# A change to a kernel

A Trainium2 kernel in Tile. Each change is traced through the code before it is run; then its result is given, and at the end why.

## The inputs

From the reference program:

~~~python
kernel_name = 'mk_xattn_ffn_d4_seqx_r8_cc85b9'
~~~

The reference program's inputs, by name, type and shape:

~~~text
x: float32 [32, 64, 128]
ctx_1024: float32 [32, 64, 128]
mask_Bx1xSxS2_ik0: int32 [32, 1, 64, 64]
L0_ffn_w1: float32 [512, 128]
L0_ffn_conv_w: float32 [512, 1, 3]
L0_ffn_conv_b: float32 [512]
L0_ffn_w2: float32 [128, 512]
L1_xattn_Wk: float32 [128, 128]
L1_xattn_Wq: float32 [128, 128]
L1_xattn_Wv: float32 [128, 128]
L1_xattn_Wu: float32 [128, 128]
L1_xattn_bu: float32 [128]
L1_ffn_Wg: float32 [128, 8]
L1_ffn_bg: float32 [8]
L1_ffn_W1: float32 [8, 128, 512]
L1_ffn_b1: float32 [8, 512]
L1_ffn_W2: float32 [8, 512, 128]
L1_ffn_b2: float32 [8, 128]
L2_xattn_Wq: float32 [16, 128, 8]
L2_xattn_Wk: float32 [16, 128, 8]
L2_xattn_Wv: float32 [16, 128, 8]
L2_xattn_Wo: float32 [128, 128]
L2_xattn_bo: float32 [128]
L2_ffn_phi: float32 [128, 64, 32]
L2_ffn_W: float32 [64, 128, 128]
L2_ffn_b: float32 [64, 128]
L3_xattn_Wq: float32 [128, 128]
L3_xattn_bq: float32 [128]
L3_xattn_Wk: float32 [128, 128]
L3_xattn_bk: float32 [128]
L3_xattn_Wv: float32 [128, 128]
L3_xattn_bv: float32 [128]
L3_xattn_Wo: float32 [128, 128]
L3_xattn_bo: float32 [128]
L3_ffn_proj_w: float32 [6, 128]
L3_ffn_anchors: float32 [6, 6]
L3_ffn_routing_temp: float32 []
L3_ffn_w1: float32 [6, 128, 64]
L3_ffn_w2: float32 [6, 64, 128]
~~~

## The kernel

This version passes the check below. Parts that the changes do not touch are left out, as marked.

~~~python
from contextlib import ExitStack
import concourse.bass as bass
import concourse.tile as tile
from concourse import mybir
from concourse._compat import with_exitstack
F32 = mybir.dt.float32
BF16 = mybir.dt.bfloat16
I32 = mybir.dt.int32
U32 = mybir.dt.uint32
AF = mybir.ActivationFunctionType
ALU = mybir.AluOpType
AX = mybir.AxisListType
P = 128
B, S, D = 32, 64, 128
NT = B * S // P
NG = 4
TG = NT // NG
# ... lines 18 to 24 left out
def _bc(ap, axis, n):
    u = ap.unsqueeze(axis)
    shape = list(u.shape)
    shape[axis] = n
    return u.to_broadcast(shape)
@with_exitstack
def tile_layers(ctx: ExitStack, tc: tile.TileContext, io, out):
    nc = tc.nc
    keep = ctx.enter_context(tc.tile_pool(name="keep", bufs=1, reuse_waits="tile"))
    small = ctx.enter_context(tc.tile_pool(name="small", bufs=4, reuse_waits="tile"))
# ... lines 35 to 37 left out
    pools = [
        ps_stack.enter_context(tc.tile_pool(name=n, bufs=k, space=bass.MemoryType.PSUM, reuse_waits="tile"))
# ... lines 40 to 47 left out
    def in_order(start, engine=mybir.EngineType.PE):
        ins = [i for i in nc.cur_bb.bb.instructions[start:] if i.engine == engine]
        for prev, i in zip(ins, ins[1:]):
            tc.add_manual_dep(
                i,
                prev.name,
                mybir.DependencyInfo(mybir.DependencyClass.NoSync, mybir.DependencyReason.DATA),
                reason="in order",
            )
    X = [keep.tile([P, TG, D], F32, name=f"X{g}") for g in range(NG)]
    x_rows = io["x"].rearrange("(g t p) d -> g p t d", t=TG, p=P)
# ... lines 59 to 62 left out
    nc.sync.dma_start(con, io["con"])
    nc.scalar.dma_start(X[2], x_rows[2])
    nc.sync.dma_start(X[3], x_rows[3])
    for g in range(NG):
        nc.sync.dma_start(ctxT[:, g * 512 : (g + 1) * 512], io["ctxT"][:, g * 512 : (g + 1) * 512])
# ... lines 68 to 74 left out
    def rsqrt(v, n, name):
        gi = small.tile([P, n], I32, tag="rs_i", name=f"{name}_i")
        nc.vector.tensor_scalar(gi, v.bitcast(I32), 1, None, ALU.logical_shift_right)
        gj = small.tile([P, n], I32, tag="rs_j", name=f"{name}_j")
        nc.vector.tensor_scalar(gj, gi, -1.0, float(0x5F3759DF), ALU.mult, ALU.add)
        y = gj.bitcast(F32)
        for k in range(3):
            t = small.tile([P, n], F32, tag="rs_t", name=f"{name}_t{k}")
            nc.vector.tensor_tensor(t, y, y, ALU.mult)
            u = small.tile([P, n], F32, tag="rs_u", name=f"{name}_u{k}")
            nc.vector.scalar_tensor_tensor(u, t, -0.5, v, ALU.mult, ALU.mult)
            z = small.tile([P, n], F32, tag="rs_y", name=f"{name}_y{k}")
# ... lines 87 to 89 left out
    def norm(g, name, scalar=False):
        st = small.tile([P, TG, 6], F32, tag="ln_s", name=f"{name}_s{g}")
        mv = small.tile([P, TG, 2], F32, tag="ln_m", name=f"{name}_m{g}")
# ... lines 93 to 96 left out
        v = small.tile([P, TG], F32, tag="ln_v", name=f"{name}_v{g}")
# ... lines 98 to 100 left out
        if scalar:
            shift = small.tile([P, TG], F32, tag="ln_b", name=f"{name}_b{g}")
            nc.vector.scalar_tensor_tensor(shift, mv[:, :, 0], -1.0, r, ALU.mult, ALU.mult)
            for t in range(TG):
                nc.scalar.activation(
                    xl[:, t, :], X[g][:, t, :], AF.Identity, bias=shift[:, t : t + 1], scale=r[:, t : t + 1]
                )
            return xl
        for t in range(TG):
            nc.vector.tensor_scalar(
                xl[:, t, :], X[g][:, t, :], mv[:, t, 0:1], r[:, t : t + 1], ALU.subtract, ALU.mult
            )
        return xl
    def transposed(tiles, name):
        ps = bank(f"{name}_T")
        for t, a in enumerate(tiles):
            nc.tensor.transpose(ps[:, t * P : (t + 1) * P], a, ident)
        return ps
    def norm_T(g, name, xl=None):
        if xl is None:
            xl = norm(g, name)
        ps = transposed([xl[:, t, :] for t in range(TG)], f"{name}{g}")
        xT = keep.tile([P, 512], F32, tag=f"xT{g}", name=f"{name}_xT{g}")
        nc.scalar.copy(xT, ps)
        return xl, xT
    def add_to(g, ps):
        nc.vector.tensor_tensor(
            X[g].rearrange("p t d -> p (t d)"), X[g].rearrange("p t d -> p (t d)"), ps, ALU.add
        )
    def row_to_partitions(ps, cols):
        for t in range(TG):
            nc.tensor.matmul(
                ps[:, t * P : (t + 1) * P],
                cols[:, t : t + 1].to_broadcast([P, P]),
                ident,
                start=True,
                stop=True,
            )
    f0_stack = ctx.enter_context(ExitStack())
    f0 = f0_stack.enter_context(tc.tile_pool(name="f0p", bufs=1, side="right", reuse_waits="tile"))
    l1_stack = ctx.enter_context(ExitStack())
    l1p = l1_stack.enter_context(tc.tile_pool(name="l1p", bufs=1, side="right", reuse_waits="tile"))
    kb1 = [l1p.tile([P, 8, 4, S], F32, name=f"kb1_{k}") for k in range(2)]
    vb1 = l1p.tile([P, B, 4, 2, 17], F32, name="vb1")
    k_dram = [dram.tile([P, 8, S], F32, name=f"k_dram{g}") for g in range(NG)]
    v_dram = [dram.tile([P, 8, S], F32, name=f"v_dram{g}") for g in range(NG)]
    q_dram = [dram.tile([P, 8, S], F32, name=f"q_dram{g}") for g in range(NG)]
    half1 = {}
    def l1_load(dst, src):
        for h in range(8):
            eng = nc.gpsimd if h % 2 else nc.sync
            eng.dma_start(
                dst(h, slice(h * 16, h * 16 + 16)), src.rearrange("(b k) h m -> h k b m", k=16)[h]
            )
# ... lines 155 to 162 stand in the diff
                ps[:, q * 256 : (q + 1) * 256], cq[:, q], wat[:, 1:3, :], start=True, stop=True
            )
        psv = ps.rearrange("p (q w h u) -> p w q h u", q=4, w=2, h=8)
        ks = pool.tile([P, 8, 4, 16], F32, tag="l1_ks", name=f"ks{g}", bufs=1)
        nc.scalar.copy(ks, psv[:, 0].rearrange("p q h u -> p h q u"))
        vs = pool.tile([P, 8, 16, 4], F32, tag="l1_vs", name=f"vs{g}", bufs=1)
        nc.scalar.copy(vs, psv[:, 1].rearrange("p q h u -> p h u q"))
        nc.sync.dma_start(k_dram[g], ks.rearrange("p h q u -> p h (q u)"))
        nc.sync.dma_start(v_dram[g], vs.rearrange("p h u q -> p h (u q)"))
        ps = transposed(
            [ks[:, 2 * a : 2 * a + 2].rearrange("p h q u -> p (h q u)") for a in range(4)], f"kv{g}"
        )
        psv = ps.rearrange("p (a b k) -> p a b k", a=4, b=8)
        for h in range(2):
            half = slice(h * 64, h * 64 + 64)
            nc.scalar.copy(
                vb1[half, g * 8 : g * 8 + 8, :, h, :16].rearrange("p b a k -> p a b k"), psv[half]
            )
    def l1_scores(p, qs):
        sc = banks2(f"s1_{p}")
        for t2 in range(2):
            for h in range(2):
                for b2 in range(2):
                    half = slice(h * 64, h * 64 + 64)
                    b = 4 * (p % 2) + 2 * t2 + b2
                    pe_at[0] = nc.tensor.matmul(
                        sc[b2 * 64 : b2 * 64 + 64, h * 512 + t2 * 256 : h * 512 + t2 * 256 + 256],
                        qs[half, b, :],
                        kb1[p // 2 % 2][half, b].rearrange("p h m -> p (h m)"),
                        start=True,
                        stop=True,
                    )
        return sc.rearrange("p (n m) -> p n m", m=S)
    def l1_turn(eT, e, h, name):
        ef = e.rearrange("p n m -> p (n m)")
        ps = transposed([ef[:, (4 * h + k) * P : (4 * h + k + 1) * P] for k in range(4)], name)
        nc.scalar.copy(eT[:, h].rearrange("p t a r -> p (t a r)"), ps)
    def l1_values(ps, i, eT):
        t2 = i % 2
        for hp in range(4):
            for b2 in range(2):
                nc.tensor.matmul(
                    ps[b2 * 64 : b2 * 64 + 64, t2 * 136 + hp * 34 : t2 * 136 + (hp + 1) * 34],
                    eT[:, hp // 2, t2, hp % 2, b2 * 64 : b2 * 64 + 64],
                    vb1[:, 2 * i + b2, hp].rearrange("p h k -> p (h k)"),
                    start=True,
                    stop=True,
                )
    def second_steps(pool):
        vt, sc_, e_, eT_, po_, o_ = {}, {}, {}, {}, {}, {}
        def load(g):
            vt[g] = pool.tile([P, 8, S], F32, tag="l1_vt", name=f"vt{g}")
            l1_load(lambda h, at: vt[g][at], v_dram[g])
            load_keys1(g)
        def scores(p):
            sc_[p] = l1_scores(p, vt[p // 2])
        def softmax(p):
            sv = sc_.pop(p)
            e = e_[p] = pool.tile([P, 16, S], F32, tag="l1_ve", name=f"ve{p}", bufs=2)
            mx = small.tile([P, 16], F32, tag="sm_x", name=f"vx{p}")
            nc.vector.tensor_reduce(mx, sv, AX.X, ALU.max)
            nc.scalar.copy(e, sv)
            nc.gpsimd.tensor_tensor(e, e, _bc(mx, 2, S), ALU.subtract)
            nc.scalar.activation(e, e, AF.Exp, scale=0.25)
        def turn(i):
            p, h = divmod(i, 2)
            if h == 0:
                eT_[p] = pool.tile([P, 2, 2, 2, P], F32, tag="l1_veT", name=f"veT{p}", bufs=1)
            l1_turn(eT_[p], e_[p], h, f"vt{p}_{h}")
        def values(i):
            p, t2 = divmod(i, 2)
# ... lines 234 to 249 stand in the diff
            nc.scalar.copy(oT, ps)
            ps = bank(f"vp{g}_o")
            for t in range(TG):
                nc.tensor.matmul(
                    ps[:, t * D : (t + 1) * D],
                    oT[:, t * P : (t + 1) * P],
                    wat[:, 3, :],
                    start=True,
                    stop=True,
                )
            a = half1[g] = keep.tile([P, TG, D], F32, tag=f"xT{g}", name=f"half1_{g}")
            nc.scalar.copy(a.rearrange("p t d -> p (t d)"), ps)
            nc.gpsimd.tensor_tensor(a, a, _bc(rows[:, R_BU : R_BU + D], 1, TG), ALU.add)
        def rest(p):
            for h in range(2):
# ... lines 265 to 273 stand in the diff
        at = 1 + 4 * (ly - 1)
        cT = ctxT[:, g * 512 : (g + 1) * 512]
        ps = bank(f"a{ly}k{g}")
        nc.tensor.matmul(ps, wat[:, at, :], cT, start=True, stop=True)
        ks = pool.tile([P, 512], F32, tag="ks16", name=f"a{ly}kT{g}")
        if ly == 2:
            nc.scalar.copy(ks, ps)
        else:
            nc.scalar.activation(ks, ps, AF.Identity, bias=vec[:, V_BK : V_BK + 1])
        nc.scalar.dma_start(kd[ly, g], ks)
        for q in range(2):
            ps = bank(f"a{ly}v{g}_{q}")
            for b in range(4):
                c = (4 * q + b) * S
                for h in range(2):
                    nc.tensor.matmul(
                        ps[h * 64 : h * 64 + 64, b * D : (b + 1) * D],
                        cT[:, c : c + S],
                        wat[:, at + 1, :],
                        start=True,
                        stop=True,
                    )
            psv = ps.rearrange("p (b a h k) -> p b a h k", b=4, a=8, h=2)
            for h in range(2):
                half = slice(h * 64, h * 64 + 64)
                nc.scalar.copy(vb[half, 4 * q : 4 * q + 4, :, h, :8], psv[half, :, :, h, :])
        nc.scalar.dma_start(vd[ly, g], vb.rearrange("p b a h k -> p (b a h k)"))
    identb = f0.tile([P, P], BF16, name="identb0")
    onesb = f0.tile([P, P], BF16, name="onesb")
    round_c = f0.tile([P, 1], F32, name="round_c")
    w1k = f0.tile([P, 3, 512], F32, name="w1k")
    cb3 = f0.tile([3, 512], BF16, name="cb3")
    w2q = f0.tile([P, 512], BF16, name="w2q")
    def mean_abs(name, pool):
        w = pool.tile([P, 512], F32, tag="w_f", name=f"{name}_f")
        nc.sync.dma_start(w, io[name])
        s = f0.tile([P, 1], F32, name=f"{name}_s")
        nc.vector.tensor_reduce(s, w, AX.X, ALU.add, apply_absolute_value=True)
        ps = bank(f"{name}_p")
        nc.tensor.matmul(ps[:, :1], ones, s, start=True, stop=True)
        return w, ps
    def quantised(name, w, ps, q):
        m = f0.tile([P, 1], F32, name=f"{name}_m")
        nc.vector.tensor_scalar(m, ps[:, :1], 1.0 / 65536, EPS_Q, ALU.mult, ALU.max)
        sc = f0.tile([P, 1], F32, name=f"{name}_sc")
        nc.vector.reciprocal(sc, m)
        step = f0.tile([P, 1], F32, name=f"{name}_st")
        nc.vector.reciprocal(step, sc)
        nc.vector.tensor_scalar(w, w, sc, ROUND, ALU.mult, ALU.add)
        nc.vector.tensor_scalar(w, w, -ROUND, 1.0, ALU.add, ALU.min)
        nc.vector.tensor_scalar(q if q is not None else w, w, -1.0, None, ALU.max)
        return w, step
    def conv0(pool, w1):
        cw = pool.tile([P, 3, 512], F32, tag="cw", name="cw", bufs=1)
        nc.sync.dma_start(
            cw.rearrange("p k f -> p (k f)"), io["conv"][:, : 3 * 512].to_broadcast([P, 3 * 512])
        )
        nc.gpsimd.tensor_tensor(w1k, cw, _bc(w1, 1, 3), ALU.mult)
        cb = pool.tile([1, 512], F32, name="cb", bufs=1)
        nc.sync.dma_start(cb, io["conv"][:, 3 * 512 :])
        for k in range(3):
            part = pool.tile([1, 512], BF16, name=f"cb_{k}", bufs=1)
            nc.scalar.copy(part, cb)
            nc.scalar.dma_start(cb3[k : k + 1, :], part)
            if k < 2:
                nc.gpsimd.tensor_tensor(cb, cb, part, ALU.subtract)
    def scales(am, name):
        m = small.tile([P, TG], F32, tag="q_m", name=f"{name}_m")
        nc.vector.tensor_scalar(m, am, EPS_Q, None, ALU.max)
        rc = small.tile([P, TG], F32, tag="q_r", name=f"{name}_r")
        nc.vector.reciprocal(rc, m)
        s = small.tile([P, TG], F32, tag="q_s", name=f"{name}_s")
        nc.vector.tensor_scalar(s, rc, 127.0, None, ALU.mult)
        inv = small.tile([P, TG], F32, tag="q_i", name=f"{name}_i")
        nc.vector.reciprocal(inv, s)
        return s, inv
    def token_scales(g):
        xl = norm(g, "n1")
        am = small.tile([P, TG], F32, tag="q_a", name=f"am{g}")
        nc.vector.tensor_reduce(am, xl, AX.X, ALU.max, apply_absolute_value=True)
        s1, inv1 = scales(am, f"q1_{g}")
        st1 = small.tile([P, TG], F32, tag="q_w", name=f"st1_{g}")
        nc.vector.tensor_scalar(st1, inv1, step1, None, ALU.mult)
        return xl, s1, st1
    with tc.tile_pool(name="dtw", bufs=1, reuse_waits="tile") as dp:
        db_stack = ExitStack()
        db = db_stack.enter_context(tc.tile_pool(name="dtwb", bufs=2, reuse_waits="tile"))
        cx = dp.tile([P, NT, D], F32, name="cx")
        c_rows = io["ctx"].rearrange("(g t p) d -> g p t d", t=TG, p=P)
        for g in range(NG):
            nc.sync.dma_start(cx[:, g * TG : (g + 1) * TG, :], c_rows[g])
        cost = dp.tile([B, S + 1, S + 1], F32, name="cost")
        nc.gpsimd.memset(cost[:, 0, :], BIG)
        nc.gpsimd.memset(cost[:, :, 0:1], BIG)
        nc.gpsimd.memset(cost[:, 0, 0:1], 0.0)
        rw = dp.tile([P, 16, S], F32, name="rw")
        nc.sync.dma_start(rw.rearrange("p i j -> p (i j)"), io["rw"].to_broadcast([P, 16 * S]))
        pblk = dp.tile([P, NT, P], F32, name="pblk")
        nc.gpsimd.memset(pblk, 0.0)
        nc.sync.dma_start(wat, io["wat"].rearrange("p (w e) -> p w e", e=D))
        nc.sync.dma_start(rows, io["rows"].to_broadcast([P, R_END]))
        nc.sync.dma_start(vec, io["vec"])
        nc.gpsimd.memset(onesb, 1.0)
        nc.gpsimd.memset(round_c, ROUND)
        nc.scalar.activation(round_c, round_c, AF.Sqrt)
        nc.gpsimd.memset(round_c, ROUND)
        dist = dp.tile([B, S, S], F32, tag="bij", name="dist")
        d_dram = dram.tile([B, S, S], F32, name="d_dram")
        d2ps = [bank(f"d2_{h}") for h in range(2)]
        for g in range(NG):
            h, q = divmod(g, 2)
            psv = d2ps[h].rearrange("p (t j) -> p t j", j=S)
            xl = norm(g, "n0", scalar=True)
            pt = transposed([xl[:, t, :] for t in range(TG)], f"n0{g}")
            xm = db.tile([P, 512], F32, tag="xm", name=f"xm{g}")
            nc.scalar.activation(xm, pt, AF.Copy, scale=-2.0)
            xsq = db.tile([P, 512], F32, tag="xsq", name=f"xsq{g}")
            nc.scalar.activation(xsq, pt, AF.Square)
            csq = db.tile([P, 512], F32, tag="csq", name=f"csq{g}")
            nc.scalar.activation(csq, ctxT[:, g * 512 : (g + 1) * 512], AF.Square)
            for r in range(2):
                nc.tensor.matmul(
                    psv[r * 64 : r * 64 + 64, q * TG : (q + 1) * TG, :],
                    ones[:, :64],
                    xsq.rearrange("p (t r j) -> p t r j", r=2, j=S)[:, :, r, :],
                    start=True,
                    stop=False,
                )
            for b in range(8):
                r, t = b % 2, b // 2
                at = (g * 8 + b) * S
                dst = psv[r * 64 : r * 64 + 64, q * TG + t, :]
                nc.tensor.matmul(
                    dst, ctxT[:, at : at + S], xm[:, b * S : (b + 1) * S], start=False, stop=False
                )
                nc.tensor.matmul(
                    dst, csq[:, b * S : (b + 1) * S], ones[:, :S], start=False, stop=b >= 6
                )
        start = len(nc.cur_bb.bb.instructions)
        for h in range(2):
            ps = d2ps[h]
            d2 = db.tile([P, 512], F32, tag="d2", name=f"d2s{h}")
            nc.vector.tensor_scalar(d2, ps, 0.0, None, ALU.max)
            sq = db.tile([P, 512], F32, tag="sq", name=f"sq{h}")
            nc.scalar.activation(sq, d2, AF.Sqrt)
            gi = db.tile([P, 512], I32, tag="gi", name=f"gi{h}")
            nc.vector.tensor_scalar(gi, d2.bitcast(I32), 1, None, ALU.logical_shift_right)
            nc.vector.tensor_scalar(gi, gi, -1.0, float(0x5F3759DF), ALU.mult, ALU.add)
            er = db.tile([P, 512], F32, tag="er", name=f"er{h}")
            nc.scalar.activation(er, sq, AF.Square)
            nc.vector.tensor_tensor(er, er, d2, ALU.subtract)
            nc.vector.tensor_tensor(er, er, gi.bitcast(F32), ALU.mult)
            nc.vector.scalar_tensor_tensor(sq, er, -0.5, sq, ALU.mult, ALU.add)
            for r in range(2):
                nc.sync.dma_start(
                    d_dram[16 * h : 16 * h + 16].rearrange("(t r) i j -> r i t j", r=2)[r],
                    sq[r * 64 : r * 64 + 64, :].rearrange("p (t j) -> p t j", j=S),
                )
# ... lines 432 to 442 stand in the diff
            nc.gpsimd.memset(kb, 0.0)
# ... lines 444 to 454 stand in the diff
        part = dp.tile([P, 17, S + 1], F32, name="part")
        for i in range(S):
            up = small.tile([B, S], F32, tag="dtw_m", name=f"up{i}")
            nc.vector.tensor_tensor(up, cost[:, i, 1:], cost[:, i, :S], ALU.min)
            nc.vector.tensor_tensor_scan(
                cost[:, i + 1, 1:], up, dist[:, i, :], BIG, ALU.min, ALU.add
            )
# ... lines 462 to 469 stand in the diff
        nc.vector.tensor_tensor(stp, cd, cu, ALU.min)
        nc.vector.tensor_tensor(stp, stp, cl, ALU.is_le)
        go = dp.tile([P, 16, S], F32, tag="tb", name="go")
        nc.vector.tensor_tensor(go, cd, cu, ALU.is_le)
        nc.vector.scalar_tensor_tensor(go, go, -0.75, rw, ALU.mult, ALU.add)
        nc.vector.tensor_tensor(go, go, stp, ALU.mult)
        gof = go.rearrange("p i j -> p (i j)")
        stf = stp.rearrange("p i j -> p (i j)")
        nc.vector.tensor_tensor_scan(stf, gof, gof, 0.0, ALU.max, ALU.max)
        nc.gpsimd.memset(go[:, :, 0:1], 0.0)
        nc.vector.tensor_tensor(go[:, :, 1:], stp[:, :, 1:], stp[:, :, : S - 1], ALU.subtract)
# ... lines 481 to 491 stand in the diff
        for i in range(S - 1, 0, -1):
            junk = small.tile([B, S], F32, tag="dtw_m", name=f"jk{i}")
            nc.vector.scalar_tensor_tensor(
# ... lines 495 to 503 stand in the diff
                nc.tensor.matmul(
                    ps[r * 64 : r * 64 + 64, k * NT : (k + 1) * NT],
                    at[:, k : k + S],
                    ident[:B, r:B:2],
# ... lines 508 to 513 stand in the diff
        pb = dp.tile([P, NT, S], F32, tag="tc", name="pb")
        al = {}
        for g in range(NG + 1):
            if g < NG:
                gt = slice(g * TG, (g + 1) * TG)
                io_b = _bc(iota, 1, TG)
                nc.vector.tensor_tensor(pa[:, gt], io_b, _bc(lohi[:, 0, gt], 2, S), ALU.is_ge)
                nc.vector.tensor_tensor(pb[:, gt], io_b, _bc(lohi[:, 1, gt], 2, S), ALU.is_le)
                for r in range(2):
                    half = slice(r * 64, r * 64 + 64)
                    eng = nc.gpsimd if r else nc.vector
                    eng.tensor_tensor(pblk[half, gt, half], pa[half, gt], pb[half, gt], ALU.mult)
                al[g] = bank(f"al{g}")
                for t in range(TG):
                    k = g * TG + t
                    nc.tensor.matmul(
                        al[g][:, t * D : (t + 1) * D], pblk[:, k, :], cx[:, k, :], start=True, stop=True
                    )
            if g:
                add_to(g - 1, al[g - 1])
            if g == 1:
# ... lines 535 to 544 stand in the diff
            nc.gpsimd.memset(vb16[h * 64 : h * 64 + 64, :, :, h, 8:], 1.0)
        for ly in (2, 3):
            for g in range(NG):
                keys16(ly, g, db, vb16)
        db_stack.close()
    aw = l1_stack.enter_context(tc.tile_pool(name="a1w", bufs=2, side="right", reuse_waits="tile"))
    wf = ctx.enter_context(tc.tile_pool(name="wf", bufs=1, reuse_waits="tile"))
    phi = wf.tile([P, 2048], F32, name="phi")
    bsm = wf.tile([64, D], F32, name="bsm")
    nc.gpsimd.dma_start(phi, io["phi"])
    nc.gpsimd.dma_start(bsm, io["b"])
    def project_steps(g, o, w, name, bias=None):
        oT = work.tile([P, 512], F32, tag="oT", name=f"{name}_oT")
        def turn():
            ps = transposed([o[:, t, :] for t in range(TG)], name)
            if bias is None:
                nc.scalar.copy(oT, ps)
            else:
                nc.scalar.activation(oT, ps, AF.Identity, bias=bias)
        def project():
            ps = bank(f"{name}_o")
            for t in range(TG):
                nc.tensor.matmul(
                    ps[:, t * D : (t + 1) * D], oT[:, t * P : (t + 1) * P], w, start=True, stop=True
                )
            add_to(g, ps)
        return [turn, project]
    def add_row(g, at):
        nc.gpsimd.tensor_tensor(X[g], X[g], _bc(rows[:, at : at + D], 1, TG), ALU.add)
    def l1_project(g):
        load_keys1(g)
        xl = norm(g, "n2")
        nc.gpsimd.tensor_tensor(X[g], X[g], half1.pop(g), ALU.add)
        ps = transposed([xl[:, t, :] for t in range(TG)], f"x1_{g}")
        xq = aw.tile([P, 4, 8, 16], F32, tag="xq", name=f"xq{g}")
        nc.scalar.copy(xq, ps.rearrange("p (b q k) -> p q b k", q=4, k=16))
        ps = bank(f"q1_{g}")
        for q in range(4):
            nc.tensor.matmul(
                ps[:, q * P : (q + 1) * P],
                xq[:, q].rearrange("p b k -> p (b k)"),
                wat[:, 0, :],
                start=True,
                stop=True,
            )
        qs = aw.tile([P, 8, 16, 4], F32, tag="qs", name=f"qs{g}")
        nc.scalar.copy(qs, ps.rearrange("p (q h u) -> p h u q", q=4, h=8))
        nc.sync.dma_start(q_dram[g], qs.rearrange("p h u q -> p h (u q)"))
        qv = aw.tile([P, 8, S], F32, tag="qv", name=f"qv{g}")
        l1_load(lambda h, at: qv[at], q_dram[g])
        return qv
    with tc.tile_pool(name="f0", bufs=2, reuse_waits="tile") as fw:
# ... lines 597 to 602 left out
        def tokens0(g):
# ... lines 604 to 614 left out
            psv = ps.rearrange("p (b s) -> p b s", s=S)
            nc.vector.tensor_copy(xp[:, 0, :, 1:], psv[:, :, : S - 1])
            nc.scalar.copy(xp[:, 1], psv)
            nc.scalar.copy(xp[:, 2, :, : S - 1], psv[:, :, 1:])
            act = fw.tile([P, TG, 512], F32, tag="act", name=f"act{g}")
            am2 = small.tile([P, TG], F32, tag="q_a2", name=f"am2_{g}")
            return xp, act, am2
        def hidden0(i):
# ... lines 623 to 638 left out
            if t == TG - 1:
                s2, inv2 = scales(am2, f"q2_{g}")
                st2 = small.tile([P, TG], F32, tag="q_w2", name=f"st2_{g}")
# ... lines 642 to 653 left out
        def turn0(i, n2):
# ... lines 655 to 658 left out
            nc.scalar.copy(n2T, ps[:, :512])
# ... lines 660 to 675 left out
        for i in range(NT + 7):
            if i < NT:
                hidden0(i)
            for lag, step in ((6, out0), (5, turn0), (4, quantised0)):
                if 0 <= i - lag < NT:
                    val[i - lag] = step(i - lag, val.pop(i - lag, None))
# ... lines 682 to 690 left out
    nc.gpsimd.dma_start(b2e, io["b2"])
    for e in range(0, 8, 2):
        nc.gpsimd.dma_start(w1e[:, e : e + 2], io["W1"][e : e + 2].rearrange("e p f -> p e f"))
        nc.gpsimd.dma_start(
            w2e[:, e : e + 2], io["W2"][e : e + 2].rearrange("e (c p) d -> p e c d", p=P)
        )
    def l1_softmax(p, qv):
        nm = f"s1_{p}"
        sv = l1_scores(p, qv)
        mx = small.tile([P, 16], F32, tag="sm_x", name=f"{nm}_x")
        nc.vector.tensor_reduce(mx, sv, AX.X, ALU.max)
        e = aw.tile([P, 16, S], F32, tag="sm_e1", name=f"{nm}_e", bufs=2)
        nc.vector.tensor_tensor(e, sv, _bc(mx, 2, S), ALU.subtract)
        nc.scalar.activation(e, e, AF.Exp, scale=0.25)
        return e
    def l1_divide(p, ps):
# ... lines 707 to 709 left out
        psv = ps[:, :272].rearrange("p (n k) -> p n k", k=17)
        rz = small.tile([P, 16], F32, tag="sm_r", name=f"d1_{p}_r")
        nc.vector.reciprocal(rz, psv[:, :, 16])
        nc.vector.tensor_tensor(
            outs[g][:, 2 * (p % 2) : 2 * (p % 2) + 2, :].rearrange("p t (h k) -> p (t h) k", k=16),
            psv[:, :, :16],
            _bc(rz, 2, 16),
# ... lines 717 to 721 left out
    nc.sync.dma_start(srt, io["srt"])
    wg = sp.tile([P, 8], F32, name="wg")
    nc.sync.dma_start(wg, io["Wg"])
    b1e = sp.tile([8, 512], F32, name="b1e")
    nc.sync.dma_start(b1e, io["b1"])
# ... lines 727 to 731 left out
    def top2(lg, n, tril, pool, name):
        gt = pool.tile([P, TG, n, n], F32, tag="tk_g", name=f"{name}_g")
        eq = pool.tile([P, TG, n, n], F32, tag="tk_e", name=f"{name}_e")
        other, own = _bc(lg, 2, n), _bc(lg, 3, n)
        nc.vector.tensor_tensor(gt, other, own, ALU.is_gt)
        nc.vector.tensor_tensor(eq, other, own, ALU.is_equal)
        nc.vector.tensor_tensor(
            eq.rearrange("p t a b -> p t (a b)"),
            eq.rearrange("p t a b -> p t (a b)"),
            _bc(tril, 1, TG),
# ... lines 742 to 746 left out
        m = small.tile([P, TG], F32, tag="tk_m", name=f"{name}_m")
        nc.vector.tensor_reduce(m, lg, AX.X, ALU.max)
        w = pool.tile([P, TG, n], F32, tag="tk_w", name=f"{name}_w", bufs=4)
        nc.vector.tensor_tensor(w, lg, _bc(m, 2, n), ALU.subtract)
        nc.scalar.activation(w, w, AF.Exp)
        nc.vector.scalar_tensor_tensor(w, rank, 1.5, w, ALU.is_lt, ALU.mult)
        z = small.tile([P, TG], F32, tag="tk_z", name=f"{name}_z")
        nc.vector.tensor_reduce(z, w, AX.X, ALU.add)
        rz = small.tile([P, TG], F32, tag="tk_rz", name=f"{name}_rz")
        nc.vector.reciprocal(rz, z)
        nc.vector.tensor_tensor(w, w, _bc(rz, 2, n), ALU.mult)
        return rank, w
    def weights_T(w, n, pool, name, copy=nc.vector.tensor_copy):
# ... lines 760 to 763 left out
        copy(wT, ps[:n, :])
        return wT
    def gate_steps(g):
# ... lines 767 to 778 left out
        def gate():
# ... lines 780 to 785 left out
            nc.vector.tensor_tensor(
                lg,
                ps[:, : TG * 8].rearrange("p (t e) -> p t e", e=8),
                _bc(rows[:, R_BG : R_BG + 8], 1, TG),
# ... lines 790 to 798 left out
            nc.vector.tensor_tensor(wo, oh, _bc(w, 2, 2), ALU.mult)
            wk = small.tile([P, TG, 2], F32, tag="wk", name=f"wk{g}", bufs=4)
# ... lines 801 to 803 left out
    def sort_steps(h):
        ph = phase[h]
        def places():
# ... lines 807 to 810 left out
            for t in range(TP):
                nc.tensor.matmul(
                    ps[:, (t + 1) * 8 : end].rearrange("p (t e) -> p t e", e=8),
                    ones,
                    _bc(ph["a"][:, t], 1, TP - t),
# ... lines 816 to 820 left out
            nc.vector.tensor_tensor(cmp, _bc(n_e, 2, 8), _bc(srt[:, Z_K : Z_K + 8], 1, 8), ALU.is_gt)
            te = sp.tile([P, 8], F32, tag="te", name=f"te{h}")
            nc.vector.tensor_reduce(te, cmp, AX.X, ALU.add)
            nc.vector.tensor_tensor(
                cmp, _bc(te, 1, 8), con[:, C_T8 : C_T8 + 64].rearrange("p (a b) -> p a b", b=8), ALU.mult
# ... lines 826 to 829 left out
            nc.vector.scalar_tensor_tensor(
                pos,
                _bc(tb, 1, TP),
# ... lines 833 to 838 left out
            nc.vector.tensor_tensor(po, ph["oh"], _bc(pos, 2, 2), ALU.mult)
            pf = sp.tile([P, TP, 2], F32, tag="pf", name=f"pf{h}")
            nc.vector.tensor_reduce(pf, po, AX.X, ALU.add)
            pu = ph["pos"] = small.tile([P, TP, 2], U32, tag="pu", name=f"pu{h}", bufs=2)
# ... lines 843 to 856 left out
            nc.vector.tensor_tensor(ge, _bc(iota_j[:1], 2, 8), _bc(last[:1], 1, NS), ALU.is_ge)
# ... lines 858 to 874 left out
        def slots_of():
            r = ph["r"] = sp.tile([P, TP * 2, P], BF16, tag="r", name=f"r{h}")
            nc.vector.tensor_tensor(
                r, _bc(srt[:, Z_I : Z_I + P], 1, TP * 2), _bc(ph["rf"], 2, P), ALU.is_equal
            )
            cj = sp.tile([P, TP * 2, NS], BF16, tag="cj", name=f"cj{h}")
            nc.vector.tensor_tensor(cj, _bc(iota_j, 1, TP * 2), _bc(ph["tf"], 2, NS), ALU.is_equal)
            c = ph["c"] = sp.tile([P, TP * 2, 2, NS], BF16, tag="c", name=f"c{h}")
            nc.vector.tensor_scalar(c[:, :, 0, :], cj, srt[:, Z_P : Z_P + 1], None, ALU.mult)
            nc.vector.tensor_tensor(
                c[:, :, 1, :], cj, _bc(srt[:, Z_T : Z_T + TP * 2], 2, NS), ALU.mult
# ... lines 886 to 953 left out
    def add_up_tokens(g):
        wk = share.pop(g)[1]
        yg = ys.pop(g)
# ... lines 957 to 971 left out
    outs, e_, eT_, po_ = {}, {}, {}, {}
    for g in range(NG):
# ... lines 974 to 977 left out
        later.setdefault(4 * g + 9, []).insert(0, lambda g=g, d=out_steps: d.pop(g)[1]())
    for i in range(NT + 7):
# ... lines 980 to 986 left out
        if 0 <= i - 4 < NT:
            p, t2 = divmod(i - 4, 2)
            if t2 == 0:
                po_[p] = bank(f"v1_{p}_v")
            l1_values(po_[p], i - 4, eT_[p])
            if t2:
                l1_divide(p, po_.pop(p))
        if i % TG == 3 and i + 5 < NT:
            ready[i // TG + 2] = l1_project(i // TG + 2)
        for step in later.pop(i, []):
# ... lines 997 to 1012 left out
    def queries16(ly, wq, row_at, bq=None):
# ... lines 1014 to 1019 left out
        def queries(g, pool=work, tag="oT"):
            ps = bank(f"a{ly}q{g}")
            nc.tensor.matmul(ps, wq, v.pop(g), start=True, stop=True)
            q = v["q"][g] = pool.tile([P, 512], F32, tag=tag, name=f"a{ly}qT{g}")
            if bq is None:
                nc.scalar.copy(q, ps)
# ... lines 1026 to 1030 left out
    with tc.tile_pool(name="f1w", bufs=2, reuse_waits="tile") as fw, tc.tile_pool(name="f1g", bufs=1, reuse_waits="tile") as fg:
# ... lines 1032 to 1037 left out
        def turn_tokens(m):
            xg, nt = gathered.pop(m), 3 if m % 6 == 5 else 4
# ... lines 1040 to 1043 left out
            nc.scalar.copy(xgT[m][:, : nt * P], ps[:, : nt * P])
        def hidden(n):
            h, j, m, t = tile_of(n)
            if t == 0:
                at_e[m] = nc.values_load_multi_w_load_instructions(
                    phase[h]["ei"][0:1, j : j + TG],
                    engines=(mybir.EngineType.PE,),
# ... lines 1051 to 1060 left out
        def turn_hidden(n):
            h, j, m, t = tile_of(n)
            s = hs.pop(n)
# ... lines 1064 to 1069 left out
        def outputs(n):
# ... lines 1071 to 1073 left out
            a = hT.pop(n)
# ... lines 1075 to 1082 left out
            if t == TG - 1 or j == NS - 1:
                nt = t + 1
                y = fw.tile([P, TG, D], F32, tag="ys", name=f"ys{m}")
                nc.vector.tensor_copy(
                    y[:, :nt].rearrange("p t d -> p (t d)"), yo.pop(m)[:, : nt * D]
# ... lines 1088 to 1118 left out
        for n in range(2 * NS + 3):
            for step in later.pop(NT + 7 + n, []) + ahead.pop(n, []):
# ... lines 1121 to 1132 left out
        for n in sorted(ahead):
            for step in ahead.pop(n):
# ... lines 1135 to 1145 left out
    def load_experts(c):
        wsm[c] = fa.tile([P, 8, D], F32, tag="wsm", name=f"wsm{c}", bufs=3)
        nc.sync.dma_start(wsm[c], io["W"][c * 8 : c * 8 + 8].rearrange("n p e -> p n e"))
    def logits(c, g):
        ps = banks2(f"l{c}_{g}")
        psv = ps.rearrange("p (t s) -> p t s", t=TG)
        for k in range(TG):
            nc.tensor.matmul(
                psv[:, k, :],
# ... lines 1155 to 1160 left out
        if c == 0:
            nc.vector.tensor_reduce(nmr[:, c, at], psv, AX.X, ALU.max, negate=True)
        else:
            rm = small.tile([P, TG], F32, tag="f2_rm", name=f"rm{c}_{g}")
            nc.vector.tensor_reduce(rm, psv, AX.X, ALU.max, negate=True)
            nc.vector.tensor_tensor(nmr[:, c, at], rm, nmr[:, c - 1, at], ALU.min)
        lg = fa.tile([P, TG, CS], F32, tag="lg", name=f"lg{c}_{g}", bufs=7)
        nc.scalar.copy(lg.rearrange("p t s -> p (t s)"), ps)
        e = fa.tile([P, TG, CS], F32, tag="e", name=f"e{c}_{g}", bufs=4)
        for k in range(TG):
            t = g * TG + k
            nc.scalar.activation(e[:, k, :], psv[:, k, :], AF.Exp, bias=nmr[:, c, t : t + 1])
# ... lines 1173 to 1197 left out
    def attention16(ly, q16, wo, bv=None, mask=None, after=None, before={}):
        qTs, (normalise, turn_over, queries) = q16
        kbs, vbs = kv16[ly]
        with tc.tile_pool(name=f"a{ly}", bufs=2, reuse_waits="tile", side="right") as aw:
            os_, es, eTs, later = {}, {}, {}, {}
            po = [None]
            def scores(i):
# ... lines 1205 to 1207 left out
                if mask is not None:
                    for h in range(2):
                        nc.tensor.matmul(
                            sc[:, h * 512 : (h + 1) * 512].rearrange("p (h m) -> p h m", m=S),
                            mask[0],
                            _bc(mask[1][:, g * TG + t, :], 1, 8),
# ... lines 1214 to 1228 left out
                mx = small.tile([P, 16], F32, tag="sm_x", name=f"{nm}_x")
                nc.vector.tensor_reduce(mx, scv, AX.X, ALU.max)
                e = aw.tile([P, 16, S], F32, tag="sm_e", name=f"{nm}_e", bufs=3)
                nc.vector.tensor_tensor(e, scv, _bc(mx, 2, S), ALU.subtract)
                nc.scalar.activation(e, e, AF.Exp, scale=8.0**-0.5)
                es[i] = e
            def turn_e(i):
                ef = es.pop(i).rearrange("p h m -> p (h m)")
                eT = eTs[i] = aw.tile([P, 8, P], F32, tag="eT", name=f"a{ly}_{i}_eT")
                for half in range(2):
# ... lines 1239 to 1242 left out
                    nc.scalar.copy(
                        eT[:, 4 * half : 4 * half + 4, :].rearrange("p k r -> p (k r)"), ps
                    )
            def values(i):
                g, t = divmod(i, TG)
                eT, t2 = eTs.pop(i), t % 2
                if t == 0:
                    os_[g] = aw.tile([P, TG, D], F32, tag="o", name=f"a{ly}o{g}")
                if t2 == 0:
                    po[0] = bank(f"a{ly}_{i}_o")
                ps = po[0]
                for hp in range(8):
                    for b2 in range(2):
                        nc.tensor.matmul(
                            ps[b2 * 64 : b2 * 64 + 64, t2 * 144 + hp * 18 : t2 * 144 + (hp + 1) * 18],
# ... lines 1258 to 1262 left out
                if t2:
                    psv = ps[:, :288].rearrange("p (h k) -> p h k", k=9)
                    rz = small.tile([P, 32], F32, tag="sm_r2", name=f"a{ly}_{i}_r")
                    nc.vector.reciprocal(rz, psv[:, :, 8])
                    nc.vector.tensor_tensor(
                        os_[g][:, t - 1 : t + 1, :].rearrange("p t (h k) -> p (t h) k", k=8),
                        psv[:, :, :8],
                        _bc(rz, 2, 8),
                        ALU.mult,
                    )
            for g in range(NG):
# ... lines 1274 to 1281 left out
                later.setdefault(4 * g + 8, []).append(lambda: later.pop("po")[1]())
                for k, step in enumerate(after(g)):
                    later.setdefault(4 * g + 8 + k, []).append(step)
            start = len(nc.cur_bb.bb.instructions)
            for i in range(NT + 3):
                if i in before:
                    before[i]()
                if i < NT:
                    scores(i)
# ... lines 1291 to 1294 left out
                for step in later.pop(i, []):
                    step()
            in_order(start)
# ... lines 1298 to 1300 left out
    with tc.tile_pool(name="mask", bufs=1, reuse_waits="tile", side="right") as mp:
        mi = mp.tile([P, NT, S], I32, name="mi")
        nc.sync.dma_start(mi, io["mask"].rearrange("(t p) k -> p t k", p=P))
# ... lines 1304 to 1326 left out
    for k in range(2):
        yk = fb.tile([P, 8, 2, D + 8], F32, name=f"ybuf{k}")
        nc.gpsimd.tensor_copy(
            yk[:, :, :, D:],
            _bc(con[:, C_IN : C_IN + 16].rearrange("p (j n) -> p j n", j=2), 1, 8),
# ... lines 1332 to 1334 left out
    def turn(c, g):
        e = es.pop((c, g))
# ... lines 1337 to 1342 left out
        nc.scalar.copy(cT.rearrange("p j r -> p (j r)"), pt)
        cTs[c, g] = cT
    def less_max(c, g):
        lg = lgs[c, g]
        nc.vector.tensor_tensor(lg, lg, _bc(cmx[c][:, 0, :], 1, TG), ALU.subtract)
# ... lines 1348 to 1352 left out
    def column_sum(c):
        s = sums.pop(c)
# ... lines 1355 to 1358 left out
        nc.vector.reciprocal(cmx[c][:, 0, :], zb[:, :CS])
    def dispatch(c, g):
        lg = lgs[c, g]
        nc.vector.tensor_tensor(lg, lg, _bc(cmx[c][:, 0, :], 1, TG), ALU.mult)
    def slots(s):
# ... lines 1364 to 1376 left out
        for r in range(2):
            nc.scalar.copy(sl[:, r].rearrange("p q s -> p (q s)"), ps[r])
        sls[s] = sl
    def experts(s):
        c, g = divmod(s, NG)
        sl, y = sls.pop(s), ybuf[s % 2]
        for h in range(2):
# ... lines 1384 to 1394 left out
            copy = nc.scalar.copy if h == 0 or (s + 1) % NG == 2 else nc.vector.tensor_copy
            copy(y[:, 4 * h : 4 * h + 4, :, :D], pyv)
    def combine(s):
        c, g = divmod(s, NG)
        y, cT = ybuf[s % 2], cTs.pop((c, g))
# ... lines 1400 to 1430 left out
    def finish_group(g):
        at = slice(g * TG, (g + 1) * TG)
        d = small.tile([P, TG, NC], F32, tag="f2_d", name=f"f2d{g}")
# ... lines 1434 to 1440 left out
        nc.vector.tensor_tensor(cs[:, at], cs[:, at], _bc(d, 3, 8), ALU.mult)
        z = small.tile([P, TG], F32, tag="f2_z", name=f"f2z{g}")
        nc.vector.tensor_reduce(z, cs[:, at].rearrange("p t c n -> p t (c n)"), AX.X, ALU.add)
        nc.vector.reciprocal(z, z)
        nc.vector.tensor_tensor(
            cs[:, at].rearrange("p t c n -> p t (c n)"),
            cs[:, at].rearrange("p t c n -> p t (c n)"),
            _bc(z, 2, 64),
# ... lines 1449 to 1451 left out
    def add_biases(g, z):
# ... lines 1453 to 1460 left out
        nc.scalar.copy(csT, ps[:64, :])
# ... lines 1462 to 1525 left out
    for s in range(NC * NG + 3):
# ... lines 1527 to 1534 left out
        if g > 0:
            add_biases(g - 1, zs.pop(g - 1))
# ... lines 1537 to 1546 left out
    pools.extend(
        ctx.enter_context(tc.tile_pool(name=f"{n}3", bufs=k, space=bass.MemoryType.PSUM, reuse_waits="tile"))
        for n, k in (("psb", 2), ("psm", 4))
    )
    fp = ctx.enter_context(tc.tile_pool(name="f3", bufs=2, reuse_waits="tile"))
    pw = fp.tile([P, 6], F32, name="pw", bufs=1)
    nc.sync.dma_start(pw, io["projT"])
    w1 = fp.tile([P, 6, 64], F32, name="w1x", bufs=1)
    nc.sync.dma_start(w1, io["w1x"].rearrange("e p f -> p e f"))
    w2 = fp.tile([P, 3, D], F32, name="w2x", bufs=1)
    nc.sync.dma_start(w2, io["w2x"].rearrange("(c a) f d -> (a f) c d", a=2))
    sel = fp.tile([6, 3 * P], F32, name="sel", bufs=1)
    nc.sync.dma_start(sel, io["sel"])
    rt = fp.tile([P, 1], F32, name="rt", bufs=1)
    nc.vector.tensor_scalar(rt, rows[:, R_RT : R_RT + 1], 0.1, None, ALU.max)
    nc.vector.reciprocal(rt, rt)
    anchors = rows[:, R_AN : R_AN + 36].rearrange("p (e d) -> p e d", d=6)
    o_rows = out.rearrange("(g t p) d -> g p t d", t=TG, p=P)
    def experts3(g):
# ... lines 1566 to 1570 left out
        def gate():
# ... lines 1572 to 1581 left out
            nc.vector.tensor_tensor(pr, _bc(q, 2, 6), _bc(anchors, 1, TG), ALU.mult)
# ... lines 1583 to 1587 left out
        def hidden():
            hw = v["hw"] = fp.tile([P, 3, 512], F32, tag="hw", name=f"hw{g}")
            for c in range(3):
                ps = bank(f"h3_{g}_{c}")
                nc.tensor.matmul(
                    ps,
                    w1[:, 2 * c : 2 * c + 2, :].rearrange("p e f -> p (e f)"),
# ... lines 1595 to 1599 left out
        def weigh():
            wT = weights_T(v["w"], 6, fp, f"tk3_{g}", nc.scalar.copy)
            for c in range(3):
                ps = bank(f"w3_{g}_{c}")
                nc.tensor.matmul(ps, sel[:, c * P : (c + 1) * P], wT, start=True, stop=True)
                if g < NG - 1:
                    wh = fp.tile([P, 512], F32, tag="wh", name=f"wh{g}_{c}")
                    nc.scalar.copy(wh, ps)
# ... lines 1608 to 1610 left out
        def project():
            ps = bank(f"o3_{g}")
            for t in range(TG):
                for c in range(3):
                    nc.tensor.matmul(
                        ps[:, t * D : (t + 1) * D],
                        v["hw"][:, c, t * P : (t + 1) * P],
                        w2[:, c, :],
                        start=(c == 0),
                        stop=(c == 2),
                    )
            add_to(g, ps)
            nc.sync.dma_start(o_rows[g], X[g])
        return [normalise, lambda: None, turn_over, gate, hidden, weigh, project]
# ... lines 1625 to 1632 left out
        after=experts3,
    )
def _arrays(i):
# ... lines 1636 to 1642 left out
    a["ctxq"] = c.reshape(4, 8, 4, 16, D).transpose(0, 4, 2, 1, 3).reshape(4, D, 4, P)
# ... lines 1644 to 1690 left out
    a["w1T"] = i["L0_ffn_w1"].T
# ... lines 1692 to 1703 left out
def kernel(**inputs):
# ... lines 1705 to 1709 left out
    io = {
# ... lines 1711 to 1714 left out
    with tile.TileContext(nc) as tc:
        tile_layers(tc, io, out)
    r = run_bass_kernel_spmd(nc, [{f"in_{k}": v for k, v in arrays.items()}], core_ids=[0])
    return r.results[0]["out"].reshape(B, S, D)
~~~

## The check

Each version is built for the chip and then run in the instruction-level simulator with its race detector on. The run must end, and the outputs must be finite and agree with the reference within bounds. A version can fail by a data race, a semaphore race, a deadlock, NaN or inf, wrong values, a read of memory that it has not written, or a refusal by the build. The simulator fills memory that was never written with NaN and refuses most reads of bytes that still belong to an earlier tile. Tile gives a tile its slot at its first write; tiles of one tag take their slots in the order in which the code first writes them, while other ready work may be reordered; a deadlock over slots is found when the kernel is built.

## Change 1, to the kernel above

~~~diff
--- before.py
+++ after.py
@@ -155,8 +155,8 @@
     def load_keys1(g):
         l1_load(lambda h, at: kb1[g % 2][at, :, h % 4, :], k_dram[g])
     def l1_keys(g, pool):
-        cq = pool.tile([P, 4, P], F32, tag="l1_cq", name=f"cq{g}", bufs=2)
-        nc.sync.dma_start(cq, io["ctxq"][g])
+        cq = pool.tile([P, 4, P], F32, tag="l1_cq", name=f"cq{g}", bufs=3)
+        nc.gpsimd.dma_start(cq, io["ctxq"][g])
         ps = banks2(f"kv{g}")
         for q in range(4):
             nc.tensor.matmul(
@@ -234,16 +234,18 @@
             if t2 == 0:
                 po_[p] = bank(f"vo{p}")
             l1_values(po_[p], i, eT_[p])
-            if t2:
-                g = p // 2
-                if p % 2 == 0:
-                    o_[g] = pool.tile([P, TG, D], F32, tag="l1_vo", name=f"vo{g}", bufs=1)
-                psv = po_.pop(p)[:, :272].rearrange("p (n k) -> p n k", k=17)
-                rz = small.tile([P, 16], F32, tag="sm_r", name=f"vr{p}")
-                nc.vector.reciprocal(rz, psv[:, :, 16])
-                o = o_[g][:, 2 * (p % 2) : 2 * (p % 2) + 2, :].rearrange("p t (h k) -> p (t h) k", k=16)
-                nc.scalar.copy(o, psv[:, :, :16])
-                nc.gpsimd.tensor_tensor(o, o, _bc(rz, 2, 16), ALU.mult)
+        def divide(p):
+            g = p // 2
+            if p % 2 == 0:
+                o_[g] = pool.tile([P, TG, D], F32, tag="l1_vo", name=f"vo{g}", bufs=1)
+            psv = po_.pop(p)[:, :272].rearrange("p (n k) -> p n k", k=17)
+            rz = small.tile([P, 16], F32, tag="sm_r", name=f"vr{p}")
+            nc.vector.reciprocal(rz, psv[:, :, 16])
+            o = o_[g][:, 2 * (p % 2) : 2 * (p % 2) + 2, :].rearrange("p t (h k) -> p (t h) k", k=16)
+            nc.scalar.copy(o, psv[:, :, :16])
+            nc.gpsimd.tensor_tensor(o, o, _bc(rz, 2, 16), ALU.mult)
+            if p % 2:
+                project(g)
         def project(g):
             ps = transposed([o_[g][:, t, :] for t in range(TG)], f"vp{g}")
             oT = work.tile([P, 512], F32, tag="oT", name=f"vp{g}_oT")
@@ -265,9 +267,7 @@
                 turn(2 * p + h)
             for t2 in range(2):
                 values(2 * p + t2)
-            if p % 2:
-                project(p // 2)
-        return load, scores, softmax, rest
+        return load, scores, softmax, rest, divide
     kd = {(ly, g): dram.tile([P, 512], F32, name=f"kd{ly}_{g}") for ly in (2, 3) for g in range(NG)}
     vd = {(ly, g): dram.tile([P, 8 * 8 * 18], F32, name=f"vd{ly}_{g}") for ly in (2, 3) for g in range(NG)}
     def keys16(ly, g, pool, vb):
@@ -432,11 +432,11 @@
             if h == 0:
                 w1, w1_sum = mean_abs("w1T", db)
                 w2, w2_sum = mean_abs("w2T", db)
+        start_sp = len(nc.cur_bb.bb.instructions)
         for q in range(4):
             nc.sync.dma_start(dist[:, q * 16 : q * 16 + 16], d_dram[:, q * 16 : q * 16 + 16])
-        w1, step1 = quantised("w1T", w1, w1_sum, None)
+        w1q, step1 = quantised("w1T", w1, w1_sum, None)
         _, step2 = quantised("w2T", w2, w2_sum, w2q)
-        conv0(db, w1)
         db_stack.close()
         db = db_stack.enter_context(tc.tile_pool(name="dtwv", bufs=2, reuse_waits="tile"))
         for kb in kb1:
@@ -444,11 +444,11 @@
         nc.gpsimd.memset(vb1, 0.0)
         for h in range(2):
             nc.gpsimd.memset(vb1[h * 64 : h * 64 + 64, :, :, h, 16:], 2.0)
-        second_load, second_scores, second_softmax, second_rest = second_steps(db)
+        second_load, second_scores, second_softmax, second_rest, second_divide = second_steps(db)
         for g in range(NG):
             l1_keys(g, db)
-            if g < 2:
-                second_load(g)
+        for g in range(2):
+            second_load(g)
         for p in range(2):
             second_scores(p)
         second_load(2)
@@ -462,8 +462,11 @@
             if i % 16 == 15:
                 q = i // 16
                 nc.sync.dma_start(part[q * 32 : q * 32 + 32], cost[:, q * 16 : q * 16 + 17, :])
+        in_order(start_sp, mybir.EngineType.SP)
         for p in range(2):
             second_softmax(p)
+            second_rest(p)
+            second_scores(p + 2)
         iota = con[:, C_IO : C_IO + S]
         cd, cu, cl = part[:, :16, :S], part[:, :16, 1:], part[:, 1:, :S]
         stp = dp.tile([P, 16, S], F32, tag="tc", name="stp")
@@ -481,11 +484,16 @@
         gob = dp.tile([B, S, S], F32, tag="bij", name="gob")
         for q in range(3, -1, -1):
             nc.scalar.dma_start(gob[:, q * 16 : q * 16 + 16, :], go[q * 32 : q * 32 + 32])
-        for p in range(2, 6):
-            second_rest(p - 2)
-            second_scores(p)
+        for p in range(2, 4):
             second_softmax(p)
+        for p in range(2):
+            second_divide(p)
+        for p in range(2, 4):
+            second_rest(p)
+            second_scores(p + 2)
+            second_softmax(p + 2)
         second_load(3)
+        conv0(db, w1q)
         at = dp.tile([B, S + 1], F32, name="at")
         nc.gpsimd.memset(at[:, S:], float(S - 1))
         nc.gpsimd.memset(at[:, 0:1], 0.0)
@@ -495,9 +503,10 @@
                 junk, iota[:B], at[:, i + 1 : i + 2], gob[:, i, :], ALU.is_le, ALU.mult,
                 accum_out=at[:, i : i + 1],
             )
-        for p in range(4, 6):
-            second_rest(p)
-            second_scores(p + 2)
+            if i in (40, 20):
+                second_divide(3 if i == 20 else 2)
+                second_rest(5 if i == 20 else 4)
+                second_scores(7 if i == 20 else 6)
         ps = bank("ends")
         for k in range(2):
             for r in range(2):
@@ -508,6 +517,10 @@
                     start=True,
                     stop=True,
                 )
+        for p in range(4, 6):
+            second_divide(p)
+        second_softmax(6)
+        second_rest(6)
         lohi = dp.tile([P, 2, NT], F32, name="lohi")
         nc.vector.tensor_copy(lohi, ps[:, : 2 * NT].rearrange("p (k t) -> p k t", k=2))
         pa = dp.tile([P, NT, S], F32, tag="tb", name="pa")
@@ -535,10 +548,10 @@
                 ahead0 = token_scales(0)
         in_order(start, mybir.EngineType.DVE)
         nc.vector.tensor_copy(identb, ident)
-        second_softmax(6)
         second_softmax(7)
-        second_rest(6)
         second_rest(7)
+        for p in range(6, 8):
+            second_divide(p)
         vb16 = dp.tile([P, 8, 8, 2, 9], F32, name="vb16")
         nc.gpsimd.memset(vb16, 0.0)
         for h in range(2):
~~~

### Trace

1. Hunks in order.
- `l1_cq` goes from 2 to 3 buffers, and its load moves from the SP queue to the Pool queue.
- The division moves out of `values` into `divide(p)`, which also calls `project(g)` for odd p. `rest` loses that call, and `second_steps` returns five names.
- `start_sp` is taken before the `dist` loads. `quantised("w1T", ...)` now binds `w1q`, and `conv0(db, w1)` goes away there.
- The loads of groups 0 and 1 come after all four `l1_keys`.
- `in_order(start_sp, SP)` comes after the DTW loop, then softmax/rest/scores for p = 0, 1.
- Steps 2 to 5 are regrouped after `gob`, and `conv0(db, w1q)` comes after `second_load(3)`.
- Work is inserted at i = 40 and 20 of the backtrack. Divides 4 and 5, softmax 6 and rest 6 follow "ends", and divides 6 and 7 are last.

2. `cq` load. Its shape is [P, 4, P] F32, 2 KiB per partition, with no cast. A plain HBM to SBUF DMA is legal on the Pool queue. The third slot adds 2 KiB. The matmuls still read the same tile, so the dependency is tracked.

3. Do `e` and the score banks survive the reordering? `l1_ve` has 2 slots. softmax(0) writes e0, rest(0) reads it, and softmax(1) writes e1. softmax(2) takes e0's slot after rest(0), and softmax(3) takes e1's after rest(1). rest(2) precedes softmax(4), rest(3) precedes softmax(5), rest(4) at i = 40 precedes softmax(6), and rest(5) at i = 20 precedes softmax(7). Scores: sc0 and sc1 are live through DTW. softmax(0) drains sc0 before scores(2), and softmax(1) drains sc1 before scores(3). At the end sc6 and sc7 are live, and both follow softmax(4) and softmax(5). At most two are live, as before.

4. `eT_`: `l1_veT` has one slot. rest(p) turns both halves, then `values` reads them. divide(p) does not read `veT`, so no divide holds the `l1_veT` slot. This one closes inside `rest`.

5. `po_` is now held longer. After rest(0) and rest(1), vo0 and vo1 are live until divide(0) and divide(1). Next come vo2 and vo3. At i = 40 divide(2) runs, then rest(4) takes vo4. At i = 20 divide(3) and project(1) run with vo4 live, then vo5 is taken. "ends" is added to vo4 and vo5. Later vo6 is live beside al[g] and al[g-1]. vo7 is taken by rest(7) while vo6 waits, after the al banks drained. The pool sizes are in left-out lines. The turns in rest(1) need one bank beyond vo0, and "ends" makes three live. The final re-opened pools print 4 for "psm". The early size is unseen.

6. `o_`: `l1_vo` has one slot. vo0's tile is created by divide(0), filled by divide(1), and read by project(0). divide(2) makes the next tile after that, divide(3) completes it, and project(1) reads it. Groups 2 and 3 go the same way. `project` is defined after `divide` in the closure but before any call, so the name resolves. `half1[g]` is set for all g before `l1_project`. The Pool multiply touches only SBUF `o` and `rz`; the PSUM operand goes to ScalarE and VectorE.

7. `kb1` and `vt`. load(0) fills kb1[0], and load(1) fills kb1[1]. load(2) rewrites kb1[0] after scores(0) and scores(1). scores(2) and (3) read kb1[1], and scores(4) and (5) read kb1[0] and vt2. load(3) rewrites kb1[1] only after scores(3) and takes vt1's slot, whose last reader is scores(3). scores(6) and (7) come at i = 40 and 20, after load(3). All correct.

8. SP ordering. Its chain is dist loads, ks/vs stores, the even-h loads 0, 1, 2, then the `part` stores. load(2) waits for scores(1), which needs loads 0 and 1, earlier in the chain. The part stores need `cost`, which needs `dist`, the first in the chain. Every wait points backward. The added edges give issue order only, and data waits still come from Tile.

9. `w1q`: whose bytes are they? `mean_abs("w1T", db)` does `w = pool.tile([P, 512], F32, tag="w_f", ...)` in the pool "dtwb". `quantised` with q = None writes its last step to `w` and ends `return w, step`. So `w1q` is that same dtwb tile; only the name is new. `db_stack.close()` follows, and `db` becomes "dtwv". `conv0(db, w1q)` is traced far later and executes `nc.gpsimd.tensor_tensor(w1k, cw, _bc(w1, 1, 3), ALU.mult)`. Before the change conv0 ran ahead of the close. The read now outlives its pool.

10. Do the bytes collide? In tile order, dtwb has xm, xsq, csq, d2, sq, gi, er at 2 x 2 KiB each, 28 KiB, then `w_f` from 28 to 32 KiB, with w1 in its first slot. In dtwv: l1_cq 3 x 2 = 6, l1_ks 2, l1_vs 2, l1_vt 2 x 2 = 4, l1_ve 2 x 4 = 8, l1_veT 4 and l1_vo 2. That is 28 KiB. If both pools lay out their tags in this order from one base, conv0's `cw` (6 KiB) starts at 28 KiB, on top of w1. Even another layout puts dtwv's tiles in the area of a closed pool that still has a live reader.

11. What does Tile make of that? A tile's release depends on all of its accessors, and `reuse_waits="tile"` makes an overlapping new tile wait for that release. w1's release then waits for the Pool multiply into `w1k`. That multiply reads `cw`. The first write of `cw`, its DMA, needs bytes that w1 holds until released. So cw waits for w1's release, the release for the multiply, and the multiply for cw: a cycle found at build. If the release were fixed at the close instead, cw's DMA would overwrite w1 and the multiply would read another tile's bytes.

12. Remaining places. `step1` is an f0 tile and unaffected. `w1k` and `cb3` are f0 tiles first used in the f0 phase, after conv0's new place. `vb16` and `keys16` come last in dtwv, with their order kept.

13. The regrouped attention steps hold up, apart from the unseen PSUM count. The fault is `w1q`, read by conv0 after the pool that owns it was closed and its space handed to "dtwv". The forecast is a slot wait that cannot end, found when the kernel is built. A read of another tile's data is the next most likely form, and then a plain builder refusal. A pass would need a layout in which cw misses w1's bytes.

Verdict before the run: it deadlocks (chance of passing: 17 in 100).

### Result

The version deadlocked.

~~~text
DeadlockException: Deadlock detected!
  line 1728, in kernel: with tile.TileContext(nc) as tc:
~~~

## Trying a fix

Steps 9 to 11 found it: conv0 reads w1q after its dtwb pool closed, and cw likely lies on those bytes. The DeadlockException, at line 1728, names no tile. The quantised weight needs longer-lived storage; w1k[:, 2], still unused, supplies it without extra SBUF.

~~~diff
--- before.py
+++ after.py
@@ -329,5 +329,6 @@
             cw.rearrange("p k f -> p (k f)"), io["conv"][:, : 3 * 512].to_broadcast([P, 3 * 512])
         )
-        nc.gpsimd.tensor_tensor(w1k, cw, _bc(w1, 1, 3), ALU.mult)
+        nc.gpsimd.tensor_tensor(w1k[:, :2, :], cw[:, :2, :], _bc(w1, 1, 2), ALU.mult)
+        nc.gpsimd.tensor_tensor(w1k[:, 2, :], cw[:, 2, :], w1, ALU.mult)
         cb = pool.tile([1, 512], F32, name="cb", bufs=1)
         nc.sync.dma_start(cb, io["conv"][:, 3 * 512 :])
@@ -436,5 +437,5 @@
         for q in range(4):
             nc.sync.dma_start(dist[:, q * 16 : q * 16 + 16], d_dram[:, q * 16 : q * 16 + 16])
-        w1q, step1 = quantised("w1T", w1, w1_sum, None)
+        _, step1 = quantised("w1T", w1, w1_sum, w1k[:, 2, :])
         _, step2 = quantised("w2T", w2, w2_sum, w2q)
         db_stack.close()
@@ -494,5 +495,5 @@
             second_softmax(p + 2)
         second_load(3)
-        conv0(db, w1q)
+        conv0(db, w1k[:, 2, :])
         at = dp.tile([B, S + 1], F32, name="at")
         nc.gpsimd.memset(at[:, S:], float(S - 1))
~~~

The last read of dtwb's w now precedes the close, so cw waits for nothing that needs cw. Taps 0 and 1 are multiplied first, and tap 2 then overwrites its own input elementwise, so values stay equal. No tile or byte is added. The remaining risk is a second slot cycle in PSUM or in the DVE order, because the bank counts are not printed; it looks smaller than the cured one. Chance of passing: 77 in 100.

The patched version passed the check.

The run confirms that the quantised weight's place caused the deadlock: the build ends and the values agree; the patched version was not run on a chip. It does not prove which dtwb bytes `cw` took, and `w1k[:, 2]` being "still unused" rested partly on left-out lines. The patch cures the fault and keeps `conv0` late. It gives up one thing: a single Pool multiply becomes two, with tap 2 last. No second place to mend shows.

## Why change 1 failed

Two rules of Tile decide it: a release depends on all accessors of the tile, and a slot is taken at first write. The check states only the second.

The message shows no layout, so the exact overlap stays likely. Before the change, `conv0(db, w1)` stood ahead of `db_stack.close()`, so `cw` lay in the same pool as the weight and the last read came before the space was reused.

On a chip. The build stops while the instructions are being ordered, so no program exists and nothing reaches a chip.

The trace in hindsight. The forecast was right. Steps 9 to 11 decided it. The layout in step 10 and the release behaviour in step 11 are inferred, since the message shows neither.

Step 12 is false where it says "`vb16` and `keys16` come last in dtwv". `vb16` is `dp.tile(...)`, in pool "dtw"; the `ks16` tiles of `keys16` are in dtwv. Step 8 is false where it says that scores(1) "needs loads 0 and 1": it reads `vt[p // 2]` and `kb1[p // 2 % 2]`, which for p = 1 are filled by load 0 alone. Its conclusion is unaffected, since that load is still earlier in the chain.

Step 5 rested on left-out PSUM pool sizes, and step 12 on left-out uses of `w1k`. The patched version keeps the longer-held `po_` banks, the SP chain and the single `l1_veT` and `l1_vo` slots, so those doubts do not cause a failure of this check.

To carry over. When a call is moved past a pool's close, trace each argument back through its returns to the pool that made it. Then check whether any later tile that the moved call needs, directly or through a chain of waits, can land on those bytes.
